# A change to a kernel

A Trainium2 kernel in Tile for eight cores. Each change is traced through the code before it is run; then its result is given, and at the end why.

## The inputs

From the reference program:

~~~python
kernel_name = 'mk_macaron_d1_jaxref_r4_713f3a'
~~~

The reference program's inputs, by name, type and shape, before any split over the cores:

~~~text
L0_attn_x: bfloat16 [8, 512, 256]
L0_attn_Wqkv: bfloat16 [4, 768, 256]
L0_attn_bqkv: bfloat16 [4, 768]
L0_attn_Wo: bfloat16 [4, 256, 256]
L0_attn_bo: bfloat16 [4, 256]
L0_ffn_Wc: bfloat16 [256, 32, 4]
L0_ffn_bc: bfloat16 [32, 4]
L0_ffn_W1: bfloat16 [32, 4, 256, 32]
L0_ffn_b1: bfloat16 [32, 4, 32]
L0_ffn_W2: bfloat16 [32, 4, 256, 32]
L0_ffn_b2: bfloat16 [32, 4, 256]
~~~

## The kernel

This version passes the check below.

~~~python
from contextlib import ExitStack
from concourse import mybir
from concourse.masks import make_identity
from concourse.libnrt import PhysicalAddress, logical_to_physical_core_id
from concourse.replica_groups import get_dma_mask_from_physical
CH = ("core_a", "core_b", "hbm")
BF = mybir.dt.bfloat16
F32 = mybir.dt.float32
ALU = mybir.AluOpType
ACTF = mybir.ActivationFunctionType
AX = mybir.AxisListType
ENG = mybir.EngineType
def input_shard_spec():
    return {
        "L0_attn_x": (CH, None, None),
        "L0_ffn_W1": (CH, None, None, None),
        "L0_ffn_W2": (CH, None, None, None),
        "L0_attn_Wqkv": (("core_a", "core_b"), "hbm", None),
        "L0_attn_Wo": (("core_a", "core_b"), "hbm", None),
    }
def kernel(tc, ins, outs):
    nc = tc.nc
    x = ins["L0_attn_x"]
    out = outs[0]
    with (
        tc.sbuf_pool(name="per", bufs=1) as per,
        tc.sbuf_pool(name="wk", bufs=2) as wk,
        tc.psum_pool(name="ps", bufs=1) as ps,
    ):
        turn = {"A": 0, "B": 0}
        ring = {"A": ("S", "T"), "B": ("Q", "C", "K", "C")}
        nbuf = {"S": 2, "T": 2, "C": 2, "Q": 1, "K": 1}
        def bank(tag, dt=F32, shape=None):
            shape = shape or ([128, 512] if dt == F32 else [128, 1024])
            if tag in turn:
                r = ring[tag]
                t = r[turn[tag] % len(r)]
                turn[tag] += 1
                tag = t
            return ps.tile(shape, dt, name="bk" + tag, tag=tag, bufs=nbuf[tag])
        pid = nc.sync.partition_id()
        w1s = per.tile([128, 16, 64], BF, name="w1s")
        xb = per.tile([128, 4, 256], BF, name="xb")
        wc = per.tile([128, 2, 128], BF, name="wc")
        w2s = per.tile([128, 4, 8, 32], BF, name="w2s")
        tieL = per.tile([128, 128], BF, name="tieL")
        was = per.tile([128, 4, 256], BF, name="was")
        b1 = per.tile([128, 128], BF, name="b1")
        b2 = per.tile([128, 256], BF, name="b2")
        bqkv = per.tile([128, 768], BF, name="bqkv")
        bo = per.tile([128, 256], BF, name="bo")
        nc.vector.memset(tieL[:], 0.0)
        nc.vector.memset(tieL[0:3, :], 1.0)
        nc.vector.memset(bqkv[:], 0.0)
        with tc.manual_schedule(engines={ENG.SP, ENG.Activation}):
            nc.sync.dma_start(out=w1s[:], in_=ins["L0_ffn_W1"][:, :, :, :].rearrange("e s (p h) f -> p (e s) (h f)", h=2))
            nc.scalar.dma_start(out=xb[:], in_=x[0].rearrange("(k p) d -> p k d", p=128))
            nc.sync.dma_start(out=wc[:], in_=ins["L0_ffn_Wc"][:, :, :].rearrange("(h p) e s -> p h (e s)", p=128))
            nc.scalar.dma_start(out=w2s[:].rearrange("p e q f -> p e (q f)"), in_=ins["L0_ffn_W2"][:, :, :, :].rearrange("e s (p q) f -> (s p) e (q f)", q=8))
            nc.sync.dma_start(out=tieL[0:1, :], in_=ins["L0_ffn_bc"][:, :].rearrange("e s -> (e s)").unsqueeze(0))
            nc.sync.dma_start(out=bqkv[0:4, :], in_=ins["L0_attn_bqkv"][:, :])
            nc.sync.dma_start(out=b1[:], in_=ins["L0_ffn_b1"][:, :, :].rearrange("e s f -> e (s f)").unsqueeze(0).to_broadcast([4, 32, 128]))
            nc.sync.dma_start(out=b2[:], in_=ins["L0_ffn_b2"][:, :, :].rearrange("e s d -> (e s) d"))
        order = tc.manual_schedule(engines={ENG.PE, ENG.DVE, ENG.Activation, ENG.Pool})
        order.__enter__()
        W1 = per.tile([128, 8, 1024], BF, name="W1")
        W2 = [per.tile([128, 8, 512], BF, name=f"W2{h}") for h in range(2)]
        WQ = per.tile([128, 8, 768], BF, name="WQ")
        WO = per.tile([128, 8, 256], BF, name="WO")
        ident = per.tile([128, 128], BF, name="ident")
        warm = per.tile([1, 1], F32, name="warm")
        nc.vector.memset(warm[:], 0.0)
        nc.scalar.activation(warm[:], warm[:], ACTF.Exp)
        mhalf = per.tile([128, 2], F32, name="mhalf")
        nc.vector.memset(mhalf[:], -0.5)
        tieF = per.tile([3, 32], F32, name="tieF")
        tieV = per.tile([3, 32], F32, name="tieV")
        tieH = per.tile([3, 32], BF, name="tieH")
        tieR = per.tile([128, 32], BF, name="tieR")
        masks = per.tile([128, 2], F32, name="masks")
        auxm = per.tile([128, 2], F32, name="auxm")
        ablk = [per.tile([128, 32, 4, 8], BF, name=f"ablk{a}") for a in range(2)]
        dmask = per.tile([128, 32], BF, name="dmask")
        bvD = per.tile([128, 2, 4, 128], BF, name="bvD")
        b2p = per.tile([128, 256], BF, name="b2p")
        bop = per.tile([128, 256], F32, name="bop")
        x1r = per.tile([128, 4, 256], F32, name="x1r")
        mpads = [per.tile([128, 2, 272], BF, name=f"mpad{j}") for j in range(4)]
        vps = [per.tile([128, 16, 17], BF, name=f"vp{j}") for j in range(4)]
        x1 = per.tile([128, 4, 256], F32, name="x1")
        x2 = per.tile([128, 4, 256], F32, name="x2")
        x1h = per.tile([128, 4, 256], BF, name="x1h")
        x1l = per.tile([128, 4, 256], BF, name="x1l")
        bof = per.tile([128, 256], F32, name="bof")
        ident2 = per.tile([128, 128], BF, name="ident2")
        xaT = per.tile([128, 2, 4, 128], BF, name="xaT")
        oTs = [per.tile([128, 2, 128], BF, name=f"oT{i}") for i in range(3)]
        oTp = per.tile([128, 2, 128, 4], BF, name="oTp")
        yTs = per.tile([128, 2, 128, 4], BF, name="yTs")
        ym = [per.tile([128, 256], BF, name=f"ym{j}") for j in range(4)]
        ys = [per.tile([128, 8, 256], BF, name=f"ys{j}") for j in range(4)]
        lns = {}
        def ln_t(v, k):
            st = wk.tile([128, 6], F32, name="st", tag="st", bufs=4)
            nc.vector.bn_stats(st[:], v)
            lns["t", k] = st
        def ln_pair(k, eps=1e-5):
            mv = wk.tile([128, 2, 2], F32, name="mvp", tag="mvp", bufs=2)
            for j in range(2):
                nc.vector.bn_aggr(mv[:, j], lns["t", k + j][:])
            ve = wk.tile([128, 2], F32, name="vep", tag="vep", bufs=2)
            nc.vector.tensor_scalar(ve[:], mv[:, :, 1], eps, None, ALU.add)
            rs = wk.tile([128, 2], F32, name="rsp", tag="rsp", bufs=2)
            nc.gpsimd.tensor_tensor(rs[:], ve[:], mhalf[:], ALU.pow)
            for j in range(2):
                lns["m", k + j], lns["r", k + j] = mv[:, j], rs[:, j:j + 1]
        def ln_a(v, o, k):
            nm = wk.tile([128, 1], F32, name="nm", tag="nm", bufs=4)
            nc.vector.scalar_tensor_tensor(nm[:], lns["m", k][:, 0:1], -1.0, lns["r", k], ALU.mult, ALU.mult)
            nc.scalar.activation(o, v, ACTF.Identity, bias=nm[:], scale=lns["r", k])
        def ln_p(v, o, k):
            nc.vector.tensor_scalar(o, v, lns["m", k][:, 0:1], lns["r", k], ALU.subtract, ALU.mult)
        def transposed(xn, k):
            pt = bank("S", BF, [128, 2, 128])
            for h in range(2):
                nc.tensor.transpose(pt[:, h, :], xn[:, k, h * 128:(h + 1) * 128], ident[:])
            return pt
        xn1 = wk.tile([128, 4, 256], BF, name="xn", tag="xn")
        make_identity(nc, ident[:])
        nc.gpsimd.iota(tieF[:], pattern=[[1, 32]], base=0, channel_multiplier=0, allow_small_or_imprecise_dtypes=True)
        nc.vector.memset(dmask[:], 0.0)
        for s in range(4):
            nc.vector.memset(dmask[32 * s:32 * s + 32, 8 * s:8 * s + 8], 1.0)
        nc.vector.tensor_scalar(ident2[:], ident[:], 2.0, None, ALU.mult)
        nc.vector.tensor_scalar(tieV[:], tieF[:], 1e-6 / 31.0, None, ALU.mult)
        nc.vector.tensor_copy(tieH[:], tieV[:])
        nc.vector.memset(tieR[:], 0.0)
        nc.vector.tensor_sub(tieR[0:3, :], tieV[:], tieH[:])
        nc.vector.tensor_copy(tieR[0:2, :], tieH[0:2, :])
        nc.vector.memset(tieR[0:1, :], 1.0)
        idv = ident[:].rearrange("p (r q c) -> p q r c", r=4, q=2)
        for q in range(2):
            nc.vector.tensor_reduce(masks[:, q:q + 1], idv[:, q], AX.XY, ALU.add)
            nc.vector.tensor_reduce(auxm[:, q:q + 1], idv[:, 1 - q, :, 0:1], AX.XY, ALU.add)
        for a in range(2):
            nc.gpsimd.memset(ablk[a][:, 16:32], 0.0)
        w1m = per.tile([128, 4, 2, 4, 32], BF, name="w1m")
        nc.vector.tensor_copy(w1m[:].rearrange("p e h s f -> p e s h f"),
                              w1s[:].rearrange("p (e s) (h f) -> p e s h f", s=4, h=2))
        W1v = W1[:].rearrange("p r (e h q) -> p (r e) h q", e=4, h=2)
        WQv = WQ[:].rearrange("p r (c h q) -> p r c h q", c=3, h=2)
        WOv = WO[:].rearrange("p r (h q) -> p r h q", h=2)
        stack = ExitStack()
        cc = stack.enter_context(tc.collective(replica_groups=[list(range(8))],
                                               shared_outs=[W1[:], W2[0][:], W2[1][:], WQ[:], WO[:]], sems=5))
        def send(j, dst, src):
            inc = cc.remote_dma_broadcast_einops(dst[:], src, remote_sem=cc.sems[j], repeat="R p f -> S p R f")
            return lambda: cc.wait_inc(cc.sems[j], inc, acquire=[dst[:]])
        arrive = send(0, W1, w1m[:].rearrange("p a b c d -> p (a b c d)"))
        arrive()
        w2m = [per.tile([128, 4, 128], BF, name=f"w2m{h}") for h in range(2)]
        def flip_w2(h):
            nc.vector.transpose(out=w2m[h][:], in_=w2s[:, :, 4 * h:4 * h + 4, :].rearrange("p e q f -> p e (q f)"))
        ln_t(xb[:, 0, :], 0)
        ln_t(xb[:, 1, :], 1)
        ln_pair(0)
        ln_t(xb[:, 2, :], 2)
        ln_t(xb[:, 3, :], 3)
        ln_p(xb[:, 0, :], xn1[:, 0, :], 0)
        ln_pair(2)
        ln_p(xb[:, 1, :], xn1[:, 1, :], 1)
        flip_w2(0)
        ln_p(xb[:, 2, :], xn1[:, 2, :], 2)
        ln_p(xb[:, 3, :], xn1[:, 3, :], 3)
        flip_w2(1)
        def send_w2():
            waits = [send(1 + h, W2[h], w2m[h][:].rearrange("p a b -> p (a b)")) for h in range(2)]
            for w in waits:
                w()
            late = [(was[:, 0:3, :], ins["L0_attn_Wqkv"][0].rearrange("(c p) d -> p c d", p=128), was[0:1, 0, 0:1]),
                    (was[:, 3, :], ins["L0_attn_Wo"][0], was[0:1, 3, 0:1]),
                    (bo[:], ins["L0_attn_bo"][:, :].unsqueeze(0).to_broadcast([32, 4, 256]), bo[0:1, 0:1])]
            for d, i, t in late:
                nc.gpsimd.memset(t, 0.0)
            for d, i, t in late:
                nc.sync.dma_start(out=d, in_=i)
            nc.gpsimd.memset(bvD[:], 0.0)
            nc.gpsimd.tensor_copy(b2p[:].rearrange("p (c b) -> p b c", c=8), b2[:].rearrange("p (b c) -> p b c", c=8))
            for j in range(4):
                nc.gpsimd.memset(mpads[j][:], 0.0)
                nc.gpsimd.memset(vps[j][:], 1.0)
            nc.gpsimd.memset(oTp[:], 0.0)
            nc.gpsimd.memset(yTs[:], 0.0)
        def bias_constants():
            pb = bank("A", BF, [128, 2, 4])
            for j in range(2):
                nc.tensor.transpose(pb[:, j, :], bqkv[0:4, (4 + j) * 128:(5 + j) * 128], ident[0:4, 0:4])
            for i in range(4):
                nc.vector.tensor_copy(bvD[:, :, i, i::4], pb[:, 0:2, i:i + 1].to_broadcast([128, 2, 32]))
        def send_wa():
            nc.gpsimd.tensor_scalar(bo[:], bo[:], 0.25, 0.0, ALU.mult, ALU.add)
            pt = bank("A", BF)
            for c in range(4):
                for h in range(2):
                    nc.tensor.transpose(pt[:, (c * 2 + h) * 128:(c * 2 + h + 1) * 128],
                                        was[:, c, h * 128:(h + 1) * 128], ident[:])
            waits = []
            quarter = lambda o, i: nc.scalar.activation(o, i, ACTF.Identity, scale=0.25)
            for j, dst, a, b, copy in ((3, WQ, 0, 768, nc.vector.tensor_copy), (4, WO, 768, 1024, quarter)):
                wam = per.tile([128, b - a], BF, name=f"wam{j}")
                copy(wam[:], pt[:, a:b])
                waits.append(send(j, dst, wam[:]))
            for w in waits:
                w()
            stack.close()
        def fill(tag, n, cold=False):
            b = bank(tag)
            for _ in range(n):
                nc.tensor.matmul(b[:], ident[:], (bqkv[:, 0:512] if cold else W1[:, 0, 0:512]), start=True, stop=True)
        def ffn(src, dst, xn, pre=None, post=None):
            permT = wk.tile([128, 512], BF, name="permT", tag="permT")
            perm = wk.tile([128, 4, 128], BF, name="perm", tag="perm")
            G = [wk.tile([128, 2, 128, 8], BF, name="G", tag="G", bufs=2) for _ in range(2)]
            wb, gb, xnT, ib = {}, {}, {}, {}
            def turn(k, copy=nc.scalar.copy):
                wb[k] = bank("C" if pre and k > 1 else "AB"[k // 2])
                pt = wb[k][:, 0:128].bitcast(BF)
                for h in range(2):
                    nc.tensor.transpose(pt[:, h * 128:(h + 1) * 128], xn[:, k, h * 128:(h + 1) * 128], ident[:])
                nc.tensor.matmul(wb[k][:, 128:256].rearrange("p (n t) -> p n t", t=32), tieL[:],
                                 tieR[:].unsqueeze(1).to_broadcast([128, 4, 32]), start=True, stop=False)
                xnT[k] = wk.tile([128, 2, 128], BF, name="xnT", tag="xnT", bufs=4)
                copy(xnT[k][:].rearrange("p h t -> p (h t)"), pt)
            def logits(k):
                lg = wb[k][:, 128:256].rearrange("p (n t) -> p n t", t=32)
                for h in range(2):
                    nc.tensor.matmul(lg, wc[:, h, :], xnT[k][:, h, :], start=False, stop=(h == 1))
            def pick(*ks):
                pick_max(*ks)()
            def pick_max(*ks):
                mx = {k: wk.tile([128, 4], F32, name="mx", tag="mx", bufs=4) for k in ks}
                lg = {k: wb[k][:, 128:256].rearrange("p (n t) -> p n t", t=32) for k in ks}
                for k in ks:
                    nc.vector.tensor_reduce(mx[k][:], lg[k], AX.X, ALU.max)
                def equal():
                    for k in ks:
                        nc.vector.tensor_tensor(permT[:, 128 * k:128 * k + 128].rearrange("p (n t) -> p n t", t=32), lg[k],
                                                mx[k][:].unsqueeze(2).to_broadcast([128, 4, 32]), ALU.is_equal)
                return equal
            def choose(k):
                pp = wb[k][:, 256:320].bitcast(BF)
                nc.tensor.transpose(pp, permT[:, k * 128:(k + 1) * 128], ident[:])
                nc.scalar.copy(perm[:, k, :], pp)
            def gather(a):
                gb[a] = [bank("AB"[a], shape=[128, 2, 2, 128]) for _ in range(4)]
                for i in range(2):
                    k = 2 * a + i
                    for h in range(2):
                        for j in range(4):
                            nc.tensor.matmul(gb[a][j][:, i, h, :], xn[32 * j:32 * j + 32, k, h::2],
                                             perm[32 * j:32 * j + 32, k, :], start=True, stop=True)
            def spread(a, js=range(4)):
                for j in js:
                    o = G[a][:, :, :, j::4].rearrange("p h e k -> p k h e")
                    if j % 2:
                        nc.scalar.copy(o, gb[a][j][:])
                    else:
                        nc.vector.tensor_copy(o, gb[a][j][:])
            def bias(a):
                ib[a] = [bank("AB"[a]) for _ in range(2)]
                for eb in range(2):
                    p = 64 * a + 32 * eb
                    r = slice(p, p + 32)
                    nc.tensor.matmul(ib[a][eb][:], b1[r], ident[r, p + 16 * eb:p + 16 * eb + 16].unsqueeze(2).to_broadcast([32, 16, 32]),
                                     start=True, stop=False)
            def inner(a, eb):
                for e16 in range(16):
                    e = eb * 16 + e16
                    for h in range(2):
                        nc.tensor.matmul(ib[a][eb][:, e16 * 32:(e16 + 1) * 32], W1v[:, e, h, :],
                                         G[a][:, h, 4 * e:4 * e + 4, :].rearrange("p s n -> p (s n)"),
                                         start=False, stop=(h == 1 and e16 == 15))
                if eb:
                    iv = ib[a][eb][:].rearrange("p (e s n) -> p e s n", e=16, s=4)
                    for s in range(4):
                        nc.scalar.activation(ablk[a][32 * s:32 * s + 32, 16:32, s, :],
                                             iv[32 * s:32 * s + 32, :, s, :], ACTF.Relu)
                else:
                    nc.vector.scalar_tensor_tensor(ablk[a][:, 0:16].rearrange("p e s n -> p e (s n)"),
                                                   ib[a][eb][:].rearrange("p (e q) -> p e q", e=16), 0.0,
                                                   dmask[:].unsqueeze(1).to_broadcast([128, 16, 32]), ALU.max, ALU.mult)
            rpT, rp, sb = {}, {}, {}
            def outer(a, eb, hs=(0, 1), split=False, flip=False):
                jobs = []
                for h in hs:
                    if eb == 0:
                        rpT[a, h] = wk.tile([128, 8, 128], BF, name=f"rpT{h}", tag=f"rpT{h}", bufs=2)
                    rb = bank("AB"[a])
                    for e16 in range(16):
                        e = eb * 16 + e16
                        nc.tensor.matmul(rb[:, e16 * 32:(e16 + 1) * 32], W2[h][:, e // 4, (e % 4) * 128:(e % 4) * 128 + 128],
                                         ablk[a][:, e].rearrange("p s n -> p (s n)"), start=True, stop=True)
                    o = rpT[a, h][:, :, eb * 64:eb * 64 + 64].rearrange("p n e -> p e n")
                    i = rb[:].rearrange("p (e n) -> p e n", n=8)
                    scalar = (eb == 1) != flip if len(hs) == 1 else h
                    jobs.append((nc.scalar.copy if scalar else nc.vector.tensor_copy, o, i))
                for n in ((slice(0, 4), slice(4, 8)) if split else (slice(0, 8),)):
                    for f, o, i in jobs:
                        f(o[:, :, n], i[:, :, n])
            def back(k, hs=(0, 1)):
                a = k // 2
                if k not in rp:
                    rp[k] = wk.tile([128, 4, 256], BF, name="rp", tag="rp", bufs=4)
                for h in hs:
                    tb = bank("AB"[a], BF, [128, 512])
                    for j in range(4):
                        nc.tensor.transpose(tb[:, j * 128:(j + 1) * 128], rpT[a, h][:, 4 * (k % 2) + j, :], ident[:])
                    scalar = k % 2 if len(hs) == 1 else h
                    cp = nc.scalar.copy if scalar else nc.vector.tensor_copy
                    cp(rp[k][:, :, 128 * h:128 * h + 128], tb[:].rearrange("p (j c) -> p j c", j=4))
            def scatter(k):
                sb[k] = bank("AB"[k // 2] if pre else "TQCC"[k], shape=[128, 256])
                if not pre:
                    nc.tensor.matmul(sb[k][:].rearrange("p (c b) -> p c b", c=8), ident2[:], src[:, k, :].rearrange("p (b c) -> p c b", c=8),
                                     start=True, stop=False)
                nc.tensor.matmul(sb[k][:], permT[:, 128 * k:128 * k + 128], b2p[:], start=bool(pre), stop=False)
                for j in range(4):
                    n = 4 * k + j
                    nc.tensor.matmul(sb[k][32 * j:32 * j + 32, :], permT[:, 32 * n:32 * n + 32], rp[k][:, j, :],
                                     start=False, stop=True)
            def add(k):
                nc.vector.scalar_tensor_tensor(dst(k).rearrange("p (b c) -> p b c", c=8), sb[k][:].rearrange("p (c b) -> p b c", c=8), 0.5,
                                               src[:, k, :].rearrange("p (b c) -> p b c", c=8), ALU.mult, ALU.add)
            if pre:
                us, keep, refill = pre
                for k in range(2):
                    ln_t(us[k], k)
                keep(0)
                ln_pair(0)
                for k in range(2, 4):
                    ln_t(us[k], k)
                keep(1)
                ln_pair(2)
                for k in range(2):
                    ln_p(src[:, k, :], xn[:, k, :], k)
                    turn(k)
                for k in range(2, 4):
                    ln_a(src[:, k, :], xn[:, k, :], k)
                logits(0)
                logits(1)
                pick(0, 1)
                choose(0)
                choose(1)
                turn(2, nc.vector.tensor_copy)
                turn(3, nc.vector.tensor_copy)
                gather(0)
                logits(2)
                logits(3)
                rest = pick_max(2, 3)
                spread(0)
                rest()
                choose(2)
                choose(3)
                bias(0)
                inner(0, 0)
                gather(1)
                spread(1, (0, 1))
                inner(0, 1)
                spread(1, (2, 3))
                bias(1)
                outer(0, 0)
                outer(0, 1)
                inner(1, 0)
                inner(1, 1)
                back(0)
                back(1)
                outer(1, 0)
                scatter(0)
                add(0)
                outer(1, 1, split=True)
                scatter(1)
                add(1)
                for k in (2, 3):
                    back(k)
                for k in (2, 3):
                    scatter(k)
                    add(k)
                return
            turn(0)
            turn(1)
            fill("K", 2, True)
            logits(0)
            logits(1)
            pick(0, 1)
            turn(2)
            turn(3)
            fill("K", 2, True)
            choose(0)
            choose(1)
            logits(2)
            logits(3)
            pick(2, 3)
            send_w2()
            gather(0)
            choose(2)
            choose(3)
            spread(0)
            gather(1)
            bias(0)
            spread(1)
            inner(0, 0)
            bias(1)
            inner(0, 1)
            inner(1, 0)
            inner(1, 1)
            bias_constants()
            for a in range(2):
                for eb in range(2):
                    outer(a, eb, (0,))
            for eb in range(2):
                outer(0, eb, (1,), flip=True)
            for k in range(2):
                back(k, (0,))
            send_wa()
            for eb in range(2):
                outer(1, eb, (1,), flip=True)
            for k in range(2):
                back(k, (1,))
            for k in range(2, 4):
                back(k, (0,))
            scatter(0)
            for k in range(2, 4):
                back(k, (1,))
            scatter(1)
            post(0, sb)
            for k in range(2, 4):
                scatter(k)
            post(2, sb)
        xna = wk.tile([128, 4, 256], BF, name="xn", tag="xn")
        def natural(v):
            return v.rearrange("p (b c) -> p b c", c=8)
        def keep1(k, sb):
            nc.scalar.activation(natural(x1[:, k, :]), sb[k][:].rearrange("p (c b) -> p b c", c=8), ACTF.Identity, scale=0.5)
        late = []
        def before_attention(k0, sb):
            for k in (k0, k0 + 1):
                ln_t(sb[k][:], k)
            ln_pair(k0, 4e-5)
            if k0 == 0:
                keep1(0, sb)
                keep1(1, sb)
                return
            fill("K", 4)
            def turn_a(m, copy):
                pt = transposed(xna, m)
                copy(xaT[:, :, :, 32 * m:32 * m + 32].rearrange("p h i m -> p h m i"),
                     pt[:].rearrange("p h (m i) -> p h m i", i=4))
                if m == 0:
                    fill("K", 1)
            def norm_a(k, f):
                f(sb[k][:].rearrange("p (c b) -> p b c", c=8), natural(xna[:, k, :]), k)
            norm_a(1, ln_a)
            norm_a(0, ln_p)
            turn_a(0, nc.scalar.copy)
            norm_a(3, ln_a)
            norm_a(2, ln_p)
            turn_a(1, nc.vector.tensor_copy)
            turn_a(2, nc.vector.tensor_copy)
            turn_a(3, nc.scalar.copy)
            late.extend(lambda k=k: keep1(k, sb) for k in (2, 3))
        ffn(xb, None, xn1, post=before_attention)
        def split(k):
            v = slice(k, k + 2)
            nc.gpsimd.tensor_copy(x1h[:, v], x1[:, v])
            nc.gpsimd.tensor_tensor(x1r[:, v], x1[:, v], x1h[:, v], ALU.subtract)
        split(0)
        qkb, vbs, q0s, kxs, q2s, pTs, obs, s1, s2, mts, os_, kps = ({} for _ in range(12))
        def kq(i):
            if i:
                b = bank("Q", shape=[128, 4, 128])
                qk = [b[:, g, :] for g in range(4)]
            else:
                b = [bank("T", shape=[128, 2, 128]) for _ in range(2)]
                qk = [b[g // 2][:, g % 2, :] for g in range(4)]
            for g in range(4):
                if g < 2:
                    nc.tensor.matmul(qk[g], bqkv[:, g * 128:(g + 1) * 128], ident[:, i:i + 1].to_broadcast([128, 128]),
                                     start=True, stop=False)
                for h in range(2):
                    nc.tensor.matmul(qk[g], WQv[:, 2 * i + g // 3, g % 3, h, :], xaT[:, h, i, :],
                                     start=(g >= 2 and h == 0), stop=(h == 1))
            qkb[i] = b
        def kq_out(i):
            qk = qkb[i]
            q0 = wk.tile([128, 2, 2, 128], BF, name="q0", tag="q0", bufs=4)
            kx = wk.tile([128, 2, 2, 128], BF, name="kx", tag="kx", bufs=4)
            q0s[i], kxs[i] = q0, kx
            if i == 0:
                kp = wk.tile([128, 2, 128], BF, name="kp", tag="kp", bufs=1)
                nc.scalar.copy(kp[:], qk[1][:])
                kps[0] = kp[:]
                for u in range(2):
                    nc.gpsimd.tensor_scalar(kx[:, u], kps[0], masks[:, u:u + 1], auxm[:, u:u + 1], ALU.mult, ALU.add)
                    nc.vector.tensor_scalar(q0[:, u], qk[0][:], masks[:, u:u + 1], None, ALU.mult)
                return
            c = wk.tile([128, 4, 128], BF, name="qkc", tag="qkc", bufs=4)
            nc.scalar.copy(c[:], qk[:])
            kps[i] = c[:, 2:4]
            for u in range(2):
                if i == 1:
                    nc.vector.tensor_scalar(q0[:, u], c[:, 0:2], masks[:, u:u + 1], None, ALU.mult)
                else:
                    nc.gpsimd.tensor_scalar(q0[:, u], c[:, 0:2], masks[:, u:u + 1], 0.0, ALU.mult, ALU.add)
                nc.gpsimd.tensor_scalar(kx[:, u], c[:, 2:4], masks[:, u:u + 1], auxm[:, u:u + 1], ALU.mult, ALU.add)
        def val(i, fills=0):
            b = bank("K")
            vbs[i] = b[:, 0:256]
            for _ in range(fills):
                nc.tensor.matmul(b[:], ident[:], W1[:, 0, 0:512], start=True, stop=True)
            for h in range(2):
                nc.tensor.matmul(vbs[i].rearrange("p (c e) -> p c e", c=2), xaT[:, h, i, :], WQv[:, 2 * i + 1, 1:3, h, :],
                                 start=(h == 0), stop=(h == 1))
        def bias_row(cs):
            if 0 in cs:
                vbs["b"] = bank("K", shape=[128, 256])
            b = vbs["b"]
            for c in cs:
                for h in range(2):
                    nc.tensor.matmul(b[:].rearrange("p (c e) -> p c e", c=2), bvD[:, h, c, :], WOv[:, 2 * c:2 * c + 2, h, :],
                                     start=(c == 0 and h == 0), stop=(c == 3 and h == 1))
            if 3 in cs:
                nc.scalar.copy(bof[:], b[:])
        def val_out(i):
            nc.scalar.copy(vps[i][:, :, 0:16], vbs[i].rearrange("p (h e) -> p h e", e=16))
        def scores(f, w, g, v, tag="T", mid=None):
            one, two = [], []
            if 0 <= f < 4:
                s1[f, w] = [bank("S") for _ in range(2)]
                one = [(s1[f, w][r], 2 * w + r, q0s[f], kps[f].unsqueeze(1).to_broadcast([128, 2, 2, 128])) for r in range(2)]
            if 0 <= g < 4:
                s2[g, v] = [bank(tag) for _ in range(2)]
                two = [(s2[g, v][r], 2 * v + r, kxs[g], q2s[g]) for r in range(2)]
            for n, jobs in enumerate(list(zip(one, two)) if one and two else [[j] for j in one] if mid else [one + two]):
                if n and mid:
                    mid()
                for b in range(2):
                    for u in range(2):
                        sl = (b * 2 + u) * 128
                        for sb, r, lhs, rhs in jobs:
                            p = slice(32 * r, 32 * r + 32)
                            nc.tensor.matmul(sb[:, sl:sl + 128], lhs[p, u, b, :], rhs[p, u, b, :], start=True, stop=True)
        def first_out(i, w, r2):
            r = 2 * w + r2
            nc.vector.tensor_reduce(mpads[i][:, :, 32 * r + 16:32 * r + 16 + 129:128].rearrange("p u b -> p b u"),
                                    s1[i, w][r2][:].rearrange("p (b u k) -> p b u k", b=2, u=2), AX.X, ALU.max, negate=True)
        def shift_start(i, fills=0):
            b = bank("C")
            for _ in range(fills):
                nc.tensor.matmul(b[:], ident[:], W1[:, 0, 0:512], start=True, stop=True)
            mts[i] = b[:, 0:256].bitcast(BF)
        def shift(i):
            if i not in mts:
                shift_start(i)
            for u in range(2):
                for b in range(2):
                    nc.tensor.transpose(mts[i][:, (u * 2 + b) * 128:(u * 2 + b + 1) * 128],
                                        mpads[i][:, u, 16 * u + b * 128:16 * u + b * 128 + 128], ident[:])
        def shift_out(i):
            q2 = wk.tile([128, 2, 2, 128], BF, name="q2", tag="q2")
            nc.vector.tensor_tensor(q2[:].rearrange("p u b t -> p (u b t)"), mts[i], q0s[i][:].rearrange("p u b t -> p (u b t)"), ALU.add)
            q2s[i] = q2
        def second_out(i, w):
            for r2 in range(2):
                pT = wk.tile([128, 512], BF, name="pT", tag="pT", bufs=16)
                nc.scalar.activation(pT[:], s2[i, w][r2][:], ACTF.Exp, scale=0.25)
                pTs[i, 2 * w + r2] = pT
        def weigh_start(i, tag="C", fills=0):
            b = bank(tag)
            for _ in range(fills):
                nc.tensor.matmul(b[:], ident[:], W1[:, 0, 0:512], start=True, stop=True)
            obs[i] = b[:, 0:272].rearrange("p (h e) -> p h e", e=17)
        def weigh(i, w, tag="C"):
            if i not in obs or (i == 3 and w):
                weigh_start(i, tag)
            for r in (2 * w, 2 * w + 1):
                for b in range(2):
                    for u in range(2):
                        sl = (b * 2 + u) * 128
                        hd = 8 * b + 2 * r + u
                        nc.tensor.matmul(obs[i][:, hd, :], pTs[i, r][:, sl:sl + 128], vps[i][:, hd, :], start=True, stop=True)
        def weigh_out(i):
            ob = obs[i]
            rc = wk.tile([128, 16], F32, name="rc", tag="rc")
            nc.vector.reciprocal(rc[:], ob[:, :, 16])
            o = wk.tile([128, 16, 16], BF, name="o", tag="o")
            nc.vector.tensor_tensor(o[:], ob[:, :, 0:16], rc[:].unsqueeze(2).to_broadcast([128, 16, 16]), ALU.mult)
            os_[i] = o
        def weigh_half(w):
            ob = obs[3].rearrange("p (b w x) e -> p b w x e", b=2, w=2)[:, :, w]
            rc = wk.tile([128, 2, 4], F32, name="rch", tag="rch")
            nc.vector.reciprocal(rc[:], ob[:, :, :, 16])
            if w == 0:
                os_[3] = wk.tile([128, 16, 16], BF, name="o", tag="o")
            nc.vector.tensor_tensor(os_[3][:].rearrange("p (b w x) e -> p b w x e", b=2, w=2)[:, :, w], ob[:, :, :, 0:16],
                                    rc[:].unsqueeze(3).to_broadcast([128, 2, 4, 16]), ALU.mult)
        def turn_o(i, tag="C"):
            ot = bank(tag, BF, [128, 2, 128])
            for h in range(2):
                nc.tensor.transpose(ot[:, h, :], os_[i][:, 8 * h:8 * h + 8, :].rearrange("p a b -> p (a b)"), ident[:])
            nc.scalar.copy(oTp[:, :, :, 3] if i == 3 else oTs[i][:], ot[:])
        ubs = []
        ubanks = []
        def project_start(t):
            b = bank(t, shape=[128, 2, 256])
            ubs.extend(b[:, j, :] for j in range(2))
            ubanks.append(b)
        def warm_up(n):
            for _ in range(n):
                nc.tensor.matmul(ubanks[-1][:].rearrange("p a b -> p (a b)"), ident[:], W1[:, 0, 0:512], start=True, stop=True)
        def project_more(u, parts):
            b = ubanks[u]
            for p in parts:
                nc.tensor.matmul(b[:], ident[:], (x1h, x1l)[p][:, 2 * u:2 * u + 2], start=(p == 0), stop=False)
        def project(i, tag, copy, fills=0):
            b = bank(tag)
            for _ in range(fills):
                nc.tensor.matmul(b[:], ident[:], W1[:, 0, 0:512], start=True, stop=True)
            z = b[:, 0:256].rearrange("p (c m) -> p c m", c=2)
            for c in range(2):
                for h in range(2):
                    nc.tensor.matmul(z[:, c, :], WOv[:, 2 * i + c, h, :], oTs[i][:, h, :], start=(h == 0), stop=(h == 1))
            copy(yTs[:, :, :, i], z)
        def unpermute(ks):
            for k in ks:
                for c in range(2):
                    nc.tensor.matmul(ubs[k][:, 128 * c:128 * c + 128],
                                     yTs[:, c, 32 * k:32 * k + 32, :].rearrange("p a b -> p (a b)"), ident[:],
                                     start=False, stop=(c == 1 and k % 2 == 1))
        def project_last(ks):
            for k in ks:
                for h in range(2):
                    nc.tensor.matmul(ubs[k].rearrange("p (c e) -> p c e", c=2),
                                     oTp[:, h, 32 * k:32 * k + 32, :].rearrange("p a b -> p (a b)"),
                                     WOv[:, 6:8, h, :], start=False, stop=False)
        def at(f, i, *a):
            if 0 <= i < 4:
                f(i, *a)
        kq(0)
        kq_out(0)
        for f in late:
            f()
        kq(1)
        scores(0, 0, 9, 1)
        first_out(0, 0, 0)
        first_out(0, 0, 1)
        kq_out(1)
        val(0)
        val_out(0)
        bias_row((0, 1))
        scores(0, 1, 9, 0)
        kq(2)
        first_out(0, 1, 0)
        first_out(0, 1, 1)
        kq_out(2)
        for f in range(1, 4):
            scores(f, 0, f - 2, 1)
            first_out(f, 0, 0)
            shift(f - 1)
            shift_out(f - 1)
            first_out(f, 0, 1)
            at(second_out, f - 2, 1)
            if f == 1:
                kq(3)
                split(2)
            if f == 2:
                val(1)
                val_out(1)
                project_start("Q")
            if f == 3:
                val(3)
                val_out(3)
            scores(f, 1, f - 1, 0, mid=(lambda: project_more(0, (f - 2,))) if f > 1 else None)
            if f == 2:
                val(2)
            first_out(f, 1, 0)
            first_out(f, 1, 1)
            second_out(f - 1, 0)
            if f == 1:
                kq_out(3)
                bias_row((2, 3))
                nc.gpsimd.tensor_tensor(bop[:], bof[:], bo[:], ALU.add)
                for k in range(4):
                    nc.gpsimd.tensor_tensor(x1l[:, k], x1r[:, k], bop[:], ALU.add)
            if f == 2:
                val_out(2)
        for w in range(2):
            weigh(0, w, "K")
        shift_start(3, 1)
        scores(9, 0, 2, 1)
        second_out(2, 1)
        shift(3)
        weigh_out(0)
        shift_out(3)
        weigh_start(1, "C", 2)
        scores(9, 0, 3, 0, "S")
        second_out(3, 0)
        weigh(1, 0)
        weigh(1, 1)
        weigh_out(1)
        scores(9, 0, 3, 1)
        second_out(3, 1)
        weigh(2, 0)
        weigh(2, 1)
        weigh_out(2)
        turn_o(0)
        turn_o(1, "S")
        weigh(3, 0, "S")
        weigh_half(0)
        project_start("K")
        project_more(1, (0,))
        weigh(3, 1, "T")
        weigh_half(1)
        turn_o(2)
        project(0, "S", nc.vector.tensor_copy)
        project(1, "T", nc.scalar.copy)
        project_more(1, (1,))
        turn_o(3)
        project(2, "C", nc.vector.tensor_copy)
        project_last((0, 1))
        unpermute((0, 1))
        project_last((2, 3))
        unpermute((2, 3))
        idle = bank("S")
        def refill(n):
            for _ in range(n):
                nc.tensor.matmul(idle[:], ident[:], W1[:, 0, 0:512], start=True, stop=True)
        refill(6)
        def keep(j):
            nc.scalar.activation(x2[:, 2 * j:2 * j + 2], ubanks[j][:], ACTF.Identity)
        ov = out[:, :, :].rearrange("r (k p) d -> p r k d", p=128)
        with tc.collective(replica_groups=[list(range(8))], shared_outs=[t[:] for t in ys], sems=4) as cc:
            xn2 = wk.tile([128, 4, 256], BF, name="xn", tag="xn")
            ffn(x2, lambda k: ym[k][:], xn2, pre=(ubs, keep, refill))
            order.__exit__(None, None, None)
            cc.wait_entry_barrier(synchronizes=[t[:] for t in ys])
            for j in range(4):
                for arm in tc.SwitchCoreId([ENG.Pool], n=128):
                    rank = arm.logical % 8
                    phys = [logical_to_physical_core_id(arm.logical - rank + r, arm.node_id_4) for r in range(8)]
                    mask = [get_dma_mask_from_physical(p, phys[0]) for p in phys]
                    if rank:
                        pa = PhysicalAddress.from_phys(phys[0])
                        cc.remote_dma(ys[j][:, rank, :], ym[j][:], remote_sem=cc.sems[j], pid=pa.pnc, routing_id=pa.rid,
                                      dma_engine_mask=mask[rank])
                    else:
                        cc.wait_inc(cc.sems[j], sum(m.bit_count() for m in mask[1:]), acquire=[ys[j][:]])
            with tc.If(pid == 0):
                for j in range(4):
                    nc.sync.dma_start(out=ov[:, 0, j, :], in_=ym[j][:])
                    nc.sync.dma_start(out=ov[:, 1:8, j, :], in_=ys[j][:, 1:8, :])
~~~

## The check

Each version is built for the chip and then run in the instruction-level simulator with its race detector on. The run must end, and the outputs must be finite and agree with the reference within bounds. A version can fail by a data race, a semaphore race, a deadlock, NaN or inf, wrong values, a read of memory that it has not written, or a refusal by the build. The simulator fills memory that was never written with NaN and refuses most reads of bytes that still belong to an earlier tile. Tile gives a tile its slot at its first write; tiles of one tag take their slots in the order in which the code first writes them, while other ready work may be reordered; a deadlock over slots is found when the kernel is built.

## Change 1, to the kernel above

~~~diff
--- before.py
+++ after.py
@@ -262,7 +262,7 @@
             def spread(a, js=range(4)):
                 for j in js:
                     o = G[a][:, :, :, j::4].rearrange("p h e k -> p k h e")
-                    if j % 2:
+                    if j % 2 or (j == 2 and a == 0 and pre):
                         nc.scalar.copy(o, gb[a][j][:])
                     else:
                         nc.vector.tensor_copy(o, gb[a][j][:])
@@ -349,20 +349,21 @@
                 logits(0)
                 logits(1)
                 pick(0, 1)
+                turn(2, nc.vector.tensor_copy)
                 choose(0)
                 choose(1)
-                turn(2, nc.vector.tensor_copy)
                 turn(3, nc.vector.tensor_copy)
-                gather(0)
+                refill(1)
                 logits(2)
                 logits(3)
+                gather(0)
                 rest = pick_max(2, 3)
                 spread(0)
                 rest()
+                bias(0)
+                inner(0, 0)
                 choose(2)
                 choose(3)
-                bias(0)
-                inner(0, 0)
                 gather(1)
                 spread(1, (0, 1))
                 inner(0, 1)
~~~

### Trace

1. The hunks in order.
 - Hunk 1, `spread`: for `j == 2`, `a == 0` and a truthy `pre`, the copy of `gb[0][2]` into `G[0][..., 2::4]` moves from DVE to ScalarE.
 - Hunk 2a: `turn(2, ...)` moves ahead of `choose(0)` and `choose(1)` (tag C, `wb[2]`, `xnT`).
 - Hunk 2b: a new `refill(1)` writes `idle` (tag S).
 - Hunk 2c: `logits(2)` and `logits(3)` move ahead of `gather(0)`.
 - Hunk 2d: `bias(0)` and `inner(0, 0)` move ahead of `choose(2)` and `choose(3)`.

2. Hunk 1. `pre` is the tuple `(ubs, keep, refill)` in the second ffn and None in the first. For j=0 the test is false, for j=2 it is true, and j=1,3 go to ScalarE as before. `spread(1, ...)` has a=1 and is unchanged.
 The operand is fp32 PSUM `[128,2,2,128]` into a strided bf16 SBUF view, the same form that j=1 uses. The Trainium skill's PSUM page lets ScalarE read PSUM. Columns 2 and 6 of G[0] are still written once, before `inner` in the code. Legal and complete.

3. `refill(1)`: is `idle` still owned when it is written? `idle = bank("S")` is first written by `refill(6)`, before the second ffn. S has two slots.
 The A turns of the first ffn are: turns 2, gather 4, bias 2, `bias_constants` 1, outer with a=0 four, back(0) and back(1) four, `send_wa` 1. That totals 18, which is even, so the second ffn begins at S. Then `wb[0]`=S, `wb[1]`=T, and `gather(0)` takes S,T,S,T.
 At `refill(1)` the S slots hold `idle` and `wb[0]`, and no third S tile has been first written. The bytes are still `idle`'s.

4. Does the longer life of `idle` block a slot for ever? `gb[0][0]` and `gb[0][2]` need both S slots. One is released after `refill(1)`, the other after the `perm` copy of `choose(0)`. Both stand earlier than `gather(0)` in the PE and ACT orders.
 For T, `wb[1]` is released by `choose(1)`, also earlier; the other T slot comes from `project(1, "T")`, whose copy is long past. No later instruction is needed to free any of the four.

5. Operands of `refill(1)`: `ident` and `W1[:, 0, 0:512]`. `arrive()` acquired W1 and the first collective closed in `send_wa`; the second collective lists only `ys`. The result is never read, and `start=True` clears bits only in `idle`'s bank, where no group is open. Harmless.

6. `turn(2)` before `choose(0)`. Does PE wait on something behind it? `turn(2)` needs `xn[:, 2]`, from `ln_a`, which is traced before `logits(0)`. Its DVE copy follows `pick(0, 1)` on DVE, and the `permT` that `choose(0)` reads comes from that pick. PE waits only backwards.
 `wb[2]` and `wb[3]` take the two C slots; earlier C users ended with `project(2, "C")` and its copy. No cycle.

7. Could the accumulation in `wb[2]` be spoilt? `tieL` times `tieR` opens columns 128:256 with `start=True`; `logits(2)` adds with `start=False`. Between them PE writes `wb[0]`, `wb[1]`, `wb[3]` and `idle`, all in separate banks. `choose(2)`, whose transpose clears bank bits, still comes after `logits(2)` and after the max and equality reads. The sums stand.

8. `logits` before `gather(0)`: `xnT[2]` and `xnT[3]` come from DVE copies in both turns, already traced. `xnT` has four buffers for four tiles. `pick_max(2, 3)` then reads finished logits; `rest()` still writes `permT` before `choose(2)`.

9. `bias(0)` and `inner(0, 0)` early. The two A banks of `bias(0)` are S and T; they need `gb[0][0]` and `gb[0][1]` read out, which `spread(0)` does earlier on DVE and ACT. `inner(0, 0)` reads all eight n columns of G[0], covering j=0..3 including the moved j=2. Its DVE product into `ablk[0][:, 0:16]` follows `rest()`, so `choose(2)` does not depend on that product.

10. Who holds C and B meanwhile? `wb[2]` and `wb[3]` stay until `choose(2)` and `choose(3)`. The first B tiles, Q or K or C, come at `gather(1)`, after both chooses. The relative order of A calls (2 turns, 4 gather, 2 bias, outer) and of B calls is unchanged, so every ring position is as before. Q and K from `ubanks` end at `keep(1)` and the statistics, earlier.

11. ACT order: turn copies, `ln_a`, `choose(0)` and `choose(1)` copies, spread j=1,2,3, then `choose(2)` and `choose(3)` copies. DVE: picks, C-turn copies, max, j=0, equality, the `ablk` product. Each wait points to earlier work. The moved read of `gb[0][2]` is tracked by Tile like the others; that bank has no concurrent writer, since the next S tile after `ib[0][0]` is traced later and waits for its release.

12. Weighing: no fault survives. The riskiest new access is `refill(1)` on `idle`, closed by the two S slots held exactly by `idle` and `wb[0]` until `gather(0)`. The forecast is a pass.

Verdict before the run: it passes the check (chance of passing: 90 in 100).

### Result

The version passed the check.

## Why change 1 passed

A near version deadlocked:

~~~text
concourse.bass_interp.DeadlockException: Deadlock detected!
Tile bkS_1418 (needed by I-1422, InstMatmult from kernel.py::260) is waiting for a slot of tag 'S' of pool 'ps' (bufs=2); all of that tag's slots are held by bkS_1328, bkS_1416.
If the tiles on a line above must be live at the same time, raise bufs= for their tag or give some of them another tag.
Core 0, ins I-1423, InstMatmult from kernel.py::260 deadlocked waiting for instruction I-1422, InstMatmult from kernel.py::260 to start in instruction I-1423
Core 0, ins I-1424, InstMatmult from kernel.py::260 deadlocked waiting for instruction I-1423, InstMatmult from kernel.py::260 to start in instruction I-1424
[cut]
~~~

From that version to this one:

~~~diff
--- before.py
+++ after.py
@@ -354,8 +354,8 @@
                 choose(1)
                 turn(3, nc.vector.tensor_copy)
+                refill(1)
                 logits(2)
                 logits(3)
                 gather(0)
-                refill(1)
                 rest = pick_max(2, 3)
                 spread(0)
~~~

The easiest place to break is the S tag, which has two slots (`"S": 2`). `idle = bank("S")` occupies one slot from `refill(6)` until its last use, and `wb[0]` occupies the other. `gather(0)` takes S, T, S, T, and its inner loop over `j` first-writes all four tiles before `spread(0)` can read any. Both S slots must therefore be free of earlier tiles by then.

`refill(1)` before `gather(0)` makes that true: it is the last use of `idle`, and PE reaches it without needing a slot from the gather. `choose(0)` has already ended the use of `wb[0]`.

The near version placed `refill(1)` after `gather(0)`. Its message says `bkS_1418` waits for tag 'S', held by `bkS_1328` and `bkS_1416`. These are likely `gb[0][2]`, `idle` and `gb[0][0]`. The waiting instruction I-1422 is a matmul, and I-1423 and I-1424 queue behind it. `refill(1)`, which would end the use of `idle`, stood behind the gather under `manual_schedule` on PE. `gb[0][0]` could be freed only by `spread(0)`, which needs the gather to finish.

The slot rule comes from the account of Tile under "The check", the counts and the place of `refill(1)` from the code and the diff, and the two held slots and the waiting matmul from the message.

On a chip. No chip run of this version is shown, and a pass in the simulator leaves that open.

The trace in hindsight. The forecast was right. Steps 3 and 4 decided it: they named the `idle` slot and closed it because its last use stands "earlier than `gather(0)`", which is the exact order that the near version reversed. Recounted, the A turns of the first ffn are 2 + 4 + 2 + 1 + 4 + 4 + 1 = 18, so the second ffn does start at S. The B turns are 2 + 4 + 2 + 4 + 4 = 16, so `gather(1)` starts at Q and takes Q, C, K, C, as step 10 allows. The pass settles the slot order of steps 3, 4, 9 and 10 and the sums of step 7 in the simulator.

To carry over. When a change adds a late write to a long-lived PSUM tile on a manually ordered engine, list who holds each slot of its tag. Check that the write stands before any group that needs all of those slots at once.
